# A change to a kernel

A Trainium2 kernel in raw Bass. Each change is traced through the code before it is run; then its result is given, and at the end why.

## The inputs

The reference program's inputs, by name, type and shape:

~~~text
L0_attn_u: float32 [8, 512, 256]
L0_attn_in_proj_w: float32 [1552, 256]
L0_attn_conv_w: float32 [1024, 1, 4]
L0_attn_conv_b: float32 [1024]
L0_attn_dt_bias: float32 [8]
L0_attn_A_log: float32 [8]
L0_attn_D: float32 [8]
L0_attn_fc_D_w: float32 [8, 512]
L0_attn_norm_w: float32 [512]
L0_attn_out_proj_w: float32 [256, 512]
L0_ffn_Wr: float32 [256, 8]
L0_ffn_br: float32 [8]
L0_ffn_W1: float32 [8, 256, 1024]
L0_ffn_b1: float32 [8, 1024]
L0_ffn_W2: float32 [8, 1024, 256]
L0_ffn_b2: float32 [8, 256]
L1_attn_Wq: float32 [256, 256]
L1_attn_Wk: float32 [256, 256]
L1_attn_Wv: float32 [256, 256]
L1_attn_Wo: float32 [256, 256]
L1_attn_W_down_kv: float32 [256, 64]
L1_attn_W_up_k: float32 [64, 256]
L1_attn_W_up_v: float32 [64, 256]
L1_ffn_router_w: float32 [8, 256]
L1_ffn_router_b: float32 [8]
L1_ffn_experts_inter: float32 [7, 256, 1024]
L1_ffn_experts_out: float32 [7, 1024, 256]
~~~

## The kernel

This version passes the check below. Parts that the changes do not touch are left out, as marked.

~~~python
from contextlib import ExitStack
import concourse.bass as bass
from concourse import mybir
F32 = mybir.dt.float32
I32 = mybir.dt.int32
BF16 = mybir.dt.bfloat16
ALU = mybir.AluOpType
ACT = mybir.ActivationFunctionType
AX_X = mybir.AxisListType.X
P = 128
D = 256
KD = D // P
BATCH, SEQ = 8, 512
TOK = BATCH * SEQ
NT = TOK // P
CPB = SEQ // P
# ... lines 17 to 20 left out
FT = DFF // P
DI = 512
DS = 128
NH = 8
HD = DI // NH
CONV = DI + 4 * DS
CT = CONV // P
TAPS = 4
# ... lines 29 to 34 left out
HW = D // AH
# ... lines 36 to 55 left out
    def sem(self, name):
        self.sems.append(self.nc.alloc_semaphore(name=f"{self.name}_{name}"))
        return self.sems[-1]
class Chain:
    def __init__(self, eng, sem, turn=0, per_turn=0, start=0):
        self.eng, self.sem, self.base, self.n, self.per_turn = eng, sem, turn * per_turn + start, 0, per_turn
    def link(self, ins):
        self.n += 1
        ins.then_inc(self.sem, 1)
    def wait(self):
        self.eng.wait_ge(self.sem, self.base + self.n)
    def step(self, ins):
        self.link(ins)
        self.wait()
# ... lines 70 to 77 left out
    C.before = kept.enter_context(nc.sbuf_tensor("before", [P, P], F32))
    C.after = kept.enter_context(nc.sbuf_tensor("after", [P, P], F32))
# ... lines 80 to 97 left out
def normalise(nc, C, name, x_d, w_d, width, logits, xn_all, xT_d=None, xT_all=None, merge=None):
    NR = 4
    with Space(nc, name) as s:
# ... lines 101 to 132 left out
        with nc.Block() as block:
# ... lines 134 to 236 left out
            def _(act):
                def copy(b):
                    act.wait_ge(turned, b + 1)
                    if merge is None and b >= NR:
                        act.wait_ge(xT_kept[b % NR], b // NR * 16)
                        act.wait_ge(projected, b - NR + 1)
                    at = b if merge else b % NR
                    for k in range(KD):
                        nc.scalar.copy(xT[:, at, k], psT[b % 2][k][:]).then_inc(xT_ready, 1)
                def copy_products(b):
# ... lines 247 to 249 left out
                    nc.scalar.copy(lT[:, b % 2], psL[b % 2][0:width, :]).then_inc(lT_ready, 1)
                for n in range(BATCH + 1):
                    if n < BATCH:
                        copy(n)
                    if n:
                        copy_products(n - 1)
class Places:
# ... lines 257 to 274 left out
    def count(self, nc, pool):
# ... lines 276 to 280 left out
    def scale(self, nc, pool, choice):
        pool.wait_ge(self.counted, 4)
        wide = [P, NT, self.columns]
        for k in range(self.picks):
            pool.wait_ge(self.hot, k + 1)
            for value, scale in zip(range(self.values), (self.token, choice.weight[k])):
                nc.gpsimd.tensor_tensor(self.valued[:, k, :, value], self.hot_column[:, k],
                                        scale[:].unsqueeze(2).to_broadcast(wide), ALU.mult).then_inc(self.in_column, 1)
# ... lines 289 to 464 left out
def time_steps(nc, C, logits, dt_bias_bc, a_log_bc, dt, a, a_rows_d):
    N2 = 2 * NH
    with Space(nc, "steps") as s:
# ... lines 468 to 490 left out
        with nc.Block() as block:
# ... lines 492 to 506 left out
            def _(act):
# ... lines 508 to 510 left out
                nc.scalar.activation(u[:], mag[:], ACT.Exp, scale=-1.0).then_inc(exped, 1)
# ... lines 512 to 542 left out
def mamba(nc, C, xT_d, x_d, w, dt, a, a_rows_d, out_d, choice, places):
# ... lines 544 to 552 left out
    with Space(nc, "mamba") as s:
# ... lines 554 to 556 left out
        w_fcd = s.sb("w_fcd", [P, DI // P, NH])
        taps = s.sb("taps", [P, CT, TAPS])
        conv_b = s.sb("conv_b", [P, CT])
        d_bc = s.sb("d_bc", [P, NH])
# ... lines 561 to 569 left out
        ab = s.sb("ab", [P, 2, CPB, NH])
        dtb = s.sb("dtb", [P, 2, CPB, NH])
        fac = s.sb("fac", [P, 3, 2, CPB, NH])
        dtdec = s.sb("dtdec", [P, 2, CPB, NH])
        fd = s.sb("fd", [P, CPB, NH])
        xdd = s.sb("xdd", [P, 2, DI])
        state = s.sb("state", [P, 2, CPB, DI])
        scaled = s.sb("scaled", [P, 2, DI])
        am = s.sb("am", [P, NA, 1 + NH * P + 1])
        begin = s.sb("begin", [P, 2, NH, P])
        L = s.sb("L", [P, NL, NH, P])
        xdt = s.sb("xdt", [P, 2, DI])
        xfd = s.sb("xfd", [P, 2, DI])
        yo = s.sb("yo", [P, 2, DI])
        y = s.sb("y", [P, 2, DI])
        sq = s.sb("sq", [P, DI])
        ssum = s.sb("ssum", [P, CPB])
        var = s.sb("var", [P, CPB])
        rstd = s.sb("rstd", [P, CPB])
        yT = s.sb("yT", [P, 2, DI // P, P])
        x = s.sb("x", [P, CPB, D])
        o = s.sb("o", [P, CPB, D])
        psA = [s.psum(f"psA{j}", [P, 512]) for j in range(2)]
        psS = [s.psum(f"psS{j}", [P, 4, P]) for j in range(2)]
        psG = s.psum("psG", [P, 512])
        psY = s.psum("psY", [P, DI])
        psO = [s.psum(f"psO{d}", [P, DI]) for d in range(2)]
        psC = [ps[:].rearrange("p a b -> p (a b)") for ps in psS] + [psY[:], psA[0][:]]
        gT = [ps[:, 0:2] for ps in psS]
        sums = psG[:, 256:448]
        fd_ps = psG[:, 448:480].rearrange("p (c h) -> p c h", c=CPB)
        tri = [C.before, C.after]
        table = Places(s, "table", 1, L0_TILES, 1)
        psP = psG[:, 0:L0_TILES]
        conv_in = s.sem("conv_in")
        weights_in = s.sem("weights_in")
        xT_in = s.sem("xT_in")
        x_in = s.sem("x_in")
        out_stored = s.sem("out_stored")
        padded = s.sem("padded")
        diag_ready = s.sem("diag_ready")
        wout_ready = s.sem("wout_ready")
        bank_ready = s.sem("bank_ready")
        conv_made = s.sem("conv_made")
        tap0 = s.sem("tap0")
        conv_done = s.sem("conv_done")
        xc_ready = s.sem("xc_ready")
        z_ready = s.sem("z_ready")
        tok_ready = s.sem("tok_ready")
        ab_ready = s.sem("ab_ready")
        sums_ready = s.sem("sums_ready")
        fac_ready = s.sem("fac_ready")
        dtdec_ready = s.sem("dtdec_ready")
        fd_done = s.sem("fd_done")
        fd_ready = s.sem("fd_ready")
# ... lines 625 to 630 stand in the diff
        decayed = s.sem("decayed")
        g_ready = s.sem("g_ready")
        L_ready = s.sem("L_ready")
        xdt_ready = s.sem("xdt_ready")
        diag_used = s.sem("diag_used")
        off_ready = s.sem("off_ready")
        off_scaled = s.sem("off_scaled")
        xfd_ready = s.sem("xfd_ready")
        y_read = s.sem("y_read")
        summed = s.sem("summed")
        gated = s.sem("gated")
        squared = s.sem("squared")
        var_ready = s.sem("var_ready")
        rstd_ready = s.sem("rstd_ready")
        yT_ready = s.sem("yT_ready")
        o_ready = s.sem("o_ready")
        chain = s.sem("chain")
        def drained(eng, i, use):
            last = use - 2
            if last < BT_AT:
                eng.wait_ge(conv_done, (i + 1) * CT)
            elif last < TAIL_AT:
                eng.wait_ge(tok_ready, i * (2 + CPB) + last - BT_AT + 1)
            elif (last - TAIL_AT) % 2 == 0:
                eng.wait_ge(yT_ready, i * CPB + (last - TAIL_AT) // 2 + 1)
            else:
                eng.wait_ge(o_ready, i * CPB + (last - TAIL_AT) // 2 + 1)
        def heads(ap):
            return ap.unsqueeze(2).to_broadcast([P, NH, HD])
        def by_head(ap):
            return ap.rearrange("p (h e) -> p h e", h=NH)
        with nc.Block() as block:
            @block.sync
            def _(sp):
                sp.dma_start(w_in[:], w["in_T"].rearrange("(k p) n -> p k n", p=P)[:, :, 0:DI + CONV]).then_inc(conv_in, 16)
                sp.dma_start(xT[:], xT_d[:, 0:SEQ].rearrange("(k p) t -> p k t", p=P)).then_inc(xT_in, 16)
                sp.dma_start(taps[:], w["taps"]).then_inc(conv_in, 16)
                sp.dma_start(conv_b[:], w["conv_b"]).then_inc(conv_in, 16)
                sp.dma_start(w_out[:], w["out_T"].rearrange("(k p) n -> p k n", p=P)).then_inc(weights_in, 16)
                sp.dma_start(norm_w[:], w["norm_col"]).then_inc(weights_in, 16)
                sp.dma_start(w_fcd[:], w["fcd_T"].rearrange("(k p) n -> p k n", p=P)).then_inc(weights_in, 16)
                sp.dma_start(d_bc[:], w["d_bc"]).then_inc(weights_in, 16)
                sp.dma_start(d_col[:], w["d_col"]).then_inc(weights_in, 16)
                sp.wait_ge(padded, 1)
                def decay_rows(v):
                    i, u = divmod(v, U)
                    if v >= NA:
                        sp.wait_ge(decayed, v - NA + 1)
                    row = ((i * CPB + u // 2) * 2 + u % 2) * NH
                    sp.dma_start(am[:, v % NA, 1:1 + NH * P],
                                 a_rows_d[row:row + NH, :].rearrange("h t -> (h t)").unsqueeze(0).to_broadcast([P, NH * P])
                                 ).then_inc(am_in[v % NA], 16)
                for i in range(BATCH):
                    if i:
                        sp.wait_ge(bank_ready, (i - 1) * USES + BT_AT)
# ... lines 686 to 700 left out
            def _(pe):
# ... lines 702 to 704 left out
                def conv(i, n, not_first=True):
# ... lines 706 to 710 left out
                    elif n == 2:
                        pe.wait_ge(y_read, i * CPB)
                    elif n == 3:
                        if not_first:
                            pe.wait_ge(yT_ready, i * CPB - 1)
                    else:
                        pe.wait_ge(conv_done, i * CT + n - 3)
                        if n == 7:
                            pe.wait_ge(yT_ready, i * CPB)
                    for k in range(KD):
                        mm = nc.tensor.matmul(psC[n % 4], w_in[:, k, DI + m * P:DI + (m + 1) * P], xT[:, k],
                                              start=(k == 0), stop=(k == KD - 1))
                    mm.then_inc(conv_made, 1)
                def turn(i, ahead):
                    for t in range(CPB):
                        if t < 2:
                            pe.wait_ge(off_scaled, i * 6)
                        else:
                            pe.wait_ge(z_ready, i * CPB + t - 1)
                        for k in range(KD):
                            mm = nc.tensor.matmul(psO[t % 2][:], xT[:, k, t * P:(t + 1) * P], w_in[:, k, 0:DI],
                                                  start=(k == 0), stop=(k == KD - 1))
                        mm.then_inc(bank_ready, 1)
                    pe.wait_ge(ab_ready, i + 1)
                    for q in range(3):
                        for d in range(2):
                            lhs = C.ones if q == 2 else tri[d] if q == 0 else tri[1 - d]
                            at = (q * 2 + d) * CPB * NH
                            mm = nc.tensor.matmul(sums[:, at:at + CPB * NH], lhs[:], ab[:, d], start=True, stop=True)
                    mm.then_inc(sums_ready, 1)
                    pe.wait_ge(xc_ready, i * CT + 4)
                    for d in range(2):
                        use = BT_AT + d
                        drained(pe, i, use)
                        if d == 1:
                            pe.wait_ge(o_ready, i * CPB)
                        for t in range(CPB):
                            mm = nc.tensor.transpose(psA[use % 2][:, t * P:(t + 1) * P],
                                                     xc[:, 4 + 2 * d, 1 + t * P:1 + (t + 1) * P], C.ident[:])
                        mm.then_inc(bank_ready, 1)
                    pe.wait_ge(xc_ready, (i + 1) * CT)
                    for t in range(CPB):
                        use = XT_AT + t
                        drained(pe, i, use)
                        for m in range(DI // P):
                            mm = nc.tensor.transpose(psA[use % 2][:, m * P:(m + 1) * P],
                                                     xc[:, m, 1 + t * P:1 + (t + 1) * P], C.ident[:])
                        mm.then_inc(bank_ready, 1)
                    pe.wait_ge(fac_ready, i + 1)
                    for t in range(CPB):
                        for m in range(DI // P):
                            mm = nc.tensor.matmul(fd_ps[:, t], xc[:, m, 1 + t * P:1 + (t + 1) * P], w_fcd[:, m],
                                                  start=(m == 0), stop=(m == DI // P - 1))
                    mm.then_inc(fd_done, 1)
                    def grow(k):
                        for d in range(2):
# ... lines 767 to 774 stand in the diff
                    def products(t):
                        pe.wait_ge(L_ready, i * U + (2 * t - 2 if t >= 2 else 0))
                        for e in range(2):
                            lo = t * P + (0 if e == 0 else 2)
                            mm = nc.tensor.matmul(gT[t % 2][:, e], xc[:, 4 + 2 * e, 1 + t * P:1 + (t + 1) * P],
                                                  xc[:, 5 + 2 * e, lo:lo + P], start=True, stop=True)
                        mm.then_inc(g_ready, 1)
                    def diagonal(u):
                        t, d = u // 2, u % 2
                        if d == 0:
                            pe.wait_ge(y_read, i * CPB + t)
                            pe.wait_ge(near_ready, i + 1)
                            for m in range(DI // P):
                                nc.tensor.matmul(psY[:, m * P:(m + 1) * P], near[:, m, t * P:(t + 1) * P], d_diag[:, m],
                                                 start=(m == 0), stop=False, skip_group_check=True)
                        pe.wait_ge(L_ready, i * U + u + 1)
                        pe.wait_ge(xdt_ready, i * U + u + 1)
                        for h in range(NH):
                            mm = nc.tensor.matmul(psY[:, h * HD:(h + 1) * HD], L[:, u % NL, h], xdt[:, u % 2, h * HD:(h + 1) * HD],
# ... lines 794 to 800 stand in the diff
                            nc.tensor.matmul(psO[d][:], xc[:, 5 + 2 * d, lo:lo + P], state[:, d, t],
                                             start=True, stop=True).then_inc(off_ready, 1)
                    def turn_tile(t, after_conv=False):
                        use = TAIL_AT + 2 * t
                        if after_conv:
                            pe.wait_ge(conv_done, (i + 1) * CT + 4)
                        else:
                            drained(pe, i, use)
                        pe.wait_ge(gated, i * CPB + t + 1)
                        for m in range(DI // P):
                            mm = nc.tensor.transpose(psA[use % 2][:, m * P:(m + 1) * P], y[:, t % 2, m * P:(m + 1) * P], C.ident[:])
                        mm.then_inc(bank_ready, 1)
                    def output(t):
                        use = TAIL_AT + 2 * t
                        drained(pe, i, use + 1)
                        pe.wait_ge(yT_ready, i * CPB + t + 1)
                        for m in range(DI // P):
                            mm = nc.tensor.matmul(psA[(use + 1) % 2][:, 0:D], yT[:, t % 2, m], w_out[:, m],
                                                  start=(m == 0), stop=(m == DI // P - 1))
                        mm.then_inc(bank_ready, 1)
                    products(0)
                    grow(0)
                    products(1)
                    grow(1)
                    grow(2)
                    diagonal(0)
                    for u in range(2, U + 1):
                        if u % 2 == 0 and 4 <= u < U:
                            products(u // 2)
                        diagonal(u - 1)
                        if u in (4, 6):
                            turn_tile(u // 2 - 2)
                            output(u // 2 - 2)
                    turn_tile(CPB - 2)
                    if ahead:
                        for n in range(4):
                            conv(i + 1, n)
                    output(CPB - 2)
                    if ahead:
                        conv(i + 1, 4)
                        conv(i + 1, 5)
                    turn_tile(CPB - 1, ahead)
                    if ahead:
                        conv(i + 1, 6)
                    output(CPB - 1)
                    if ahead:
                        conv(i + 1, 7)
                for n in range(CT):
                    conv(0, n, n != 3)
                    if n in (3, 5):
                        table.multiply(nc, pe, psP, 0, (n + 1) // 2)
                pe.wait_ge(weights_in, 5 * 16)
                pe.wait_ge(diag_ready, DI // P)
                pe.wait_ge(wout_ready, DI // P)
                pe.wait_ge(table.read, 1 + table.values)
                with pe.Fori(0, BATCH - 1) as b:
                    turn(b, True)
                turn(BATCH - 1, False)
            @block.scalar
            def _(act):
                act.wait_ge(conv_in, 3 * 16)
                act.wait_ge(padded, 1)
                def silu(i, n):
                    act.wait_ge(conv_done, i * CT + n + 1)
                    if n == 0:
                        act.wait_ge(diag_used, i * U)
                        act.wait_ge(off_ready, i * 6)
                        act.wait_ge(near_ready, i)
                    nc.scalar.activation(xc[:, ORDER[n], 1:1 + SEQ], acc[:, n % 4], ACT.Silu).then_inc(xc_ready, 1)
                def first_tap(i, n):
                    m = ORDER[n]
                    act.wait_ge(conv_made, i * CT + n + 1)
                    if n >= 4:
                        act.wait_ge(xc_ready, i * CT + n - 3)
                    else:
                        act.wait_ge(xc_ready, i * CT)
                    nc.scalar.activation(acc[:, n % 4], psC[n % 4], ACT.Identity, bias=conv_b[:, m:m + 1],
                                         scale=taps[:, m, TAPS - 1:TAPS]).then_inc(tap0, 1)
                def squares(i, t):
                    act.wait_ge(gated, i * CPB + t + 1)
                    if t == 0:
                        act.wait_ge(rstd_ready, i * CPB)
                    act.wait_ge(squared, i * CPB + t)
                    nc.scalar.activation(sq[:], y[:, t % 2], ACT.Square, accum_out=ssum[:, t:t + 1]).then_inc(squared, 1)
                    act.wait_ge(squared, i * CPB + t + 1)
                    nc.scalar.activation(var[:, t:t + 1], ssum[:, t:t + 1], ACT.Copy, bias=EPS, scale=1.0 / DI).then_inc(var_ready, 1)
                def turned_tile(i, t):
                    act.wait_ge(bank_ready, i * USES + TAIL_AT + 2 * t + 1)
                    if t >= 2:
                        act.wait_ge(bank_ready, i * USES + TAIL_AT + 2 * (t - 2) + 2)
                    else:
                        act.wait_ge(bank_ready, i * USES)
                    nc.scalar.copy(yT[:, t % 2], psA[(TAIL_AT + 2 * t) % 2][:].rearrange("p (m t) -> p m t", m=DI // P)).then_inc(yT_ready, 1)
                def batch(i, ahead):
                    for t in range(CPB):
                        if t == 2:
                            silu(i, CT - 2)
                            silu(i, CT - 1)
                        act.wait_ge(bank_ready, i * USES + Z_AT + t + 1)
                        if t == 0:
                            act.wait_ge(gated, i * CPB)
                        nc.scalar.activation(zs[:, t], psO[t % 2][:], ACT.Silu).then_inc(z_ready, 1)
                    act.wait_ge(sums_ready, i + 1)
                    act.wait_ge(off_scaled, i * 6)
                    nc.scalar.activation(fac[:].rearrange("p a b c h -> p (a b c h)"), sums, ACT.Exp).then_inc(fac_ready, 1)
                    for d in range(2):
                        act.wait_ge(bank_ready, i * USES + BT_AT + d + 1)
                        act.wait_ge(grown, i * 6)
                        nc.scalar.copy(Bl[:, d], psA[(BT_AT + d) % 2][:].rearrange("p (t n) -> p t n", t=CPB)).then_inc(tok_ready, 1)
                    for t in range(CPB):
                        act.wait_ge(bank_ready, i * USES + XT_AT + t + 1)
# ... lines 912 to 920 stand in the diff
                    if ahead:
                        first_tap(i + 1, 1)
                        first_tap(i + 1, 2)
                        first_tap(i + 1, 3)
                        silu(i + 1, 0)
                        silu(i + 1, 1)
                        first_tap(i + 1, 4)
                        first_tap(i + 1, 5)
                        silu(i + 1, 2)
                        silu(i + 1, 3)
                    turned_tile(i, CPB - 1)
                    if ahead:
                        first_tap(i + 1, 6)
                        first_tap(i + 1, 7)
                        silu(i + 1, 4)
                        silu(i + 1, 5)
                for n in range(CT):
                    first_tap(0, n)
                    if n % 2 == 1 and n >= 3:
                        silu(0, n - 3)
                        silu(0, n - 2)
                with act.Fori(0, BATCH - 1) as i:
                    batch(i, True)
                batch(BATCH - 1, False)
            @block.gpsimd
            def _(pool):
                table.count(nc, pool)
                nc.gpsimd.memset(xc[:, :, 0:1], 0.0)
                nc.gpsimd.memset(xc[:, :, XW - 1:XW], 0.0)
                nc.gpsimd.memset(am[:, :, 0:1], 0.0)
                nc.gpsimd.memset(am[:, :, 1 + NH * P:], 0.0).then_inc(padded, 1)
                table.scale(nc, pool, choice)
                nc.gpsimd.memset(begin[:], 0.0).then_inc(begun, 1)
                pool.wait_ge(begun, 1)
                nc.gpsimd.affine_select(out=begin[:, 0], in_=begin[:, 0], compare_op=ALU.not_equal, fill=1.0,
                                        base=-1, pattern=[[0, NH], [1, P]], channel_multiplier=-1).then_inc(begun, 1)
                nc.gpsimd.affine_select(out=begin[:, 1], in_=begin[:, 1], compare_op=ALU.not_equal, fill=1.0,
                                        base=-1, pattern=[[0, NH], [-1, P]], channel_multiplier=1).then_inc(begun, 1)
                with pool.Fori(0, BATCH) as i:
                    def rms(t):
                        pool.wait_ge(var_ready, i * CPB + t + 1)
                        nc.gpsimd.tensor_tensor(rstd[:, t:t + 1], var[:, t:t + 1], C.half[:, 0:1], ALU.pow).then_inc(rstd_ready, 1)
                    pool.wait_ge(dtdec_ready, i + 1)
                    pool.wait_ge(tok_ready, (i + 1) * (2 + CPB))
                    for k in range(CPB - 1):
                        for d in range(2):
                            n = 2 * k + d
                            t = k if d == 0 else CPB - 1 - k
                            if n >= 2:
                                pool.wait_ge(grown, i * 6 + n - 1)
                            else:
                                pool.wait_ge(grown, i * 6)
                            nc.gpsimd.tensor_tensor(by_head(xdd[:, d]), by_head(xl[:, t]), heads(dtdec[:, d, t]), ALU.mult).then_inc(xdd_ready, 1)
                    for u in range(U):
                        t, d = u // 2, u % 2
# ... lines 976 to 979 left out
                        nc.gpsimd.tensor_tensor(by_head(xdt[:, u % 2]), by_head(xl[:, t]), heads(dtb[:, d, t]), ALU.mult).then_inc(xdt_ready, 1)
                        if d == 0:
# ... lines 982 to 984 left out
                            nc.gpsimd.tensor_tensor(by_head(xfd[:, t % 2]), by_head(xl[:, t]), heads(fd[:, t]), ALU.mult).then_inc(xfd_ready, 1)
# ... lines 986 to 990 left out
            def _(dve):
# ... lines 992 to 999 left out
                    for m in range(DI // P):
                        v.tensor_scalar(d_diag[:, m], C.ident[:], d_col[:, m:m + 1], None, ALU.mult).then_inc(diag_ready, 1)
                        v.tensor_scalar(w_out[:, m], w_out[:, m], norm_w[:, m:m + 1], None, ALU.mult).then_inc(wout_ready, 1)
                CONV_LINKS = CT * 2
                LINKS = CONV_LINKS + 2 * (CPB - 2) + CPB - 2
                def steps_of(i):
                    dve.wait_ge(sums_ready, i)
                    dve.wait_ge(xdt_ready, i * U)
                    for d in range(2):
                        v.tensor_copy(dtb[:, d], dt[:, bass.ds(i * CPB, CPB), d * NH:(d + 1) * NH])
                        cp = v.tensor_copy(ab[:, d], a[:, bass.ds(i * CPB, CPB), d * NH:(d + 1) * NH])
                    cp.then_inc(ab_ready, 1)
                def other_taps(c, i, n):
                    dve.wait_ge(tap0, i * CT + n + 2)
                    for j in range(1, TAPS):
                        for q in (n, n + 1):
                            ins = v.scalar_tensor_tensor(
                                out=acc[:, q % 4, j:SEQ], in0=psC[q % 4][:, 0:SEQ - j],
                                scalar=taps[:, ORDER[q], TAPS - 1 - j:TAPS - j], in1=acc[:, q % 4, j:SEQ],
                                op0=ALU.mult, op1=ALU.add)
                            if j < TAPS - 1:
                                c.link(ins)
                            else:
                                ins.then_inc(conv_done, 1)
                        if j < TAPS - 1:
                            c.wait()
                def batch(i, ahead):
                    c = Chain(dve, chain, i, LINKS, CONV_LINKS)
                    def products_of(u):
                        t, d = u // 2, u % 2
                        if u >= NL:
                            dve.wait_ge(diag_used, i * U + u + 1 - NL)
                        else:
                            dve.wait_ge(diag_used, i * U)
                        dve.wait_ge(am_in[u % NA], (i * (U // NA) + u // NA + 1) * 16)
                        at = 0 if d == 0 else 2
                        back = -1 if d else 1
                        v.tensor_tensor_scan(L[:, u % NL].rearrange("p h t -> p (h t)")[:, ::back],
                                             am[:, u % NA, at:at + NH * P][:, ::back],
                                             begin[:, d].rearrange("p h t -> p (h t)")[:, ::back], 0.0,
                                             ALU.mult, ALU.add).then_inc(decayed, 1)
                    for u in range(NL):
                        products_of(u)
                    dve.wait_ge(ab_ready, i + 1)
                    dve.wait_ge(fac_ready, i + 1)
                    dve.wait_ge(xdd_ready, i * 6)
                    v.tensor_tensor(dtdec[:], dtb[:], fac[:, 1], ALU.mult).then_inc(dtdec_ready, 1)
                    dve.wait_ge(xc_ready, (i + 1) * CT)
                    dve.wait_ge(diag_used, i * U)
                    v.tensor_tensor(near[:], xc[:, 0:DI // P, 0:SEQ], xc[:, 0:DI // P, 2:2 + SEQ], ALU.add).then_inc(near_ready, 1)
                    dve.wait_ge(fd_done, i + 1)
                    dve.wait_ge(xfd_ready, i * CPB)
                    v.tensor_tensor(fd[:], fd_ps, d_bc[:].unsqueeze(1).to_broadcast([P, CPB, NH]), ALU.add).then_inc(fd_ready, 1)
                    def grow(k):
                        for d in range(2):
# ... lines 1055 to 1083 stand in the diff
                        dve.wait_ge(xfd_ready, i * CPB + t + 1)
                        if t >= 2:
                            dve.wait_ge(bank_ready, i * USES + TAIL_AT + 2 * (t - 2) + 1)
                            dve.wait_ge(squared, i * CPB + t - 1)
                        else:
                            dve.wait_ge(bank_ready, i * USES)
                            dve.wait_ge(squared, i * CPB)
                        v.tensor_tensor(y[:, b], psY[:], xfd[:, b], ALU.add).then_inc(y_read, 1)
                        dve.wait_ge(y_read, i * CPB + t + 1)
                        dve.wait_ge(off_scaled, i * 6 + [1, 3, 5, 6][t])
                        if 0 < t < CPB - 1:
                            c.step(v.tensor_tensor(yo[:, 0], yo[:, 0], yo[:, 1], ALU.add))
                        v.tensor_tensor(y[:, b], y[:, b], yo[:, 1 if t == 0 else 0], ALU.add).then_inc(summed, 1)
                        dve.wait_ge(summed, i * CPB + t + 1)
                        v.tensor_tensor(y[:, b], y[:, b], zs[:, t], ALU.mult).then_inc(gated, 1)
                    def outputs(t):
                        dve.wait_ge(bank_ready, i * USES + TAIL_AT + 2 * t + 2)
                        dve.wait_ge(rstd_ready, i * CPB + t + 1)
                        if t == 0:
                            dve.wait_ge(x_in, (i + 1) * 16)
                            dve.wait_ge(out_stored, i * 16)
# ... lines 1105 to 1119 stand in the diff
                            products_of(u + NL - 1)
                        if u >= 5 and u % 2 == 1:
                            outputs((u - 5) // 2)
                    if ahead:
                        steps_of(i + 1)
                        other_taps(c, i + 1, 0)
                    outputs(CPB - 2)
                    if ahead:
                        other_taps(c, i + 1, 2)
                        other_taps(c, i + 1, 4)
                    outputs(CPB - 1)
                    if ahead:
                        other_taps(c, i + 1, 6)
                        c.end()
                steps_of(0)
                start = Chain(dve, chain)
                for n in range(0, CT, 2):
                    other_taps(start, 0, n)
                own_weights()
                table.take(nc, dve, psP, places)
                with dve.Fori(0, BATCH - 1) as i:
                    batch(i, True)
                batch(BATCH - 1, False)
def one_expert_each(nc, C, w1_d, b1_col, w2_d, b2_bc, tile_expert, xn_d, places, ys_d):
    N = L0_TILES
    W2N = FT * D
    HALF = FT // 2
    NX, NY, NW = 12, 12, 4
    with Space(nc, "ffn0") as s:
        w1 = s.sb("w1", [P, NW, KD, DFF])
        w2 = s.sb("w2", [P, NE * W2N])
        b1 = s.sb("b1", [P, NE * FT])
        b2 = s.sb("b2", [P, NE * D])
        xs = s.sb("xs", [P, NX, D])
        xT = s.sb("xT", [P, 2, KD, P])
        hT = s.sb("hT", [P, 2, FT, P])
        y = s.sb("y", [P, NY, D])
        marked = s.sb("marked", [P, NE])
        psX = s.psum("psX", [P, KD, P])
        psH = [[s.psum(f"psH{b}{hf}", [P, HALF, P]) for hf in range(2)] for b in range(2)]
        psY = [s.psum(f"psY{b}", [P, D]) for b in range(2)]
        b1_in = s.sem("b1_in")
        w1_in = [s.sem(f"w1_in{b}") for b in range(NW)]
        w2_loaded = [s.sem(f"w2_loaded{e}") for e in range(NE)]
        w2_in = s.sem("w2_in")
        xs_in = [s.sem(f"xs_in{b}") for b in range(NX)]
        x_turned = s.sem("x_turned")
        xT_ready = s.sem("xT_ready")
        up_done = s.sem("up_done")
        low_ready = s.sem("low_ready")
        high_ready = s.sem("high_ready")
        down_done = s.sem("down_done")
        y_ready = s.sem("y_ready")
        y_put = [s.sem(f"y_put{b}") for b in range(NY)]
        with nc.Block() as block:
# ... lines 1175 to 1257 left out
            def _(act):
                def x_out(j):
# ... lines 1260 to 1262 left out
                    nc.scalar.copy(xT[:, j % 2], psX[:]).then_inc(xT_ready, 1)
                def relu(j):
# ... lines 1265 to 1268 left out
                    for q in range(HALF):
                        ins = nc.scalar.activation(hT[:, j % 2, q], psH[j % 2][0][:, q], ACT.Relu, bias=b1[:, bass.ds(at * FT + q, 1)])
                    ins.then_inc(low_ready, 1)
# ... lines 1272 to 1278 left out
            def _(dve):
                v = nc.vector
                def relu(j):
# ... lines 1282 to 1285 left out
                    for q in range(HALF):
                        ins = v.tensor_scalar(hT[:, j % 2, HALF + q], psH[j % 2][1][:, q], b1[:, bass.ds(at * FT + (HALF + q), 1)], 0.0,
                                              ALU.add, ALU.max)
                    ins.then_inc(high_ready, 1)
# ... lines 1290 to 1336 left out
def project(nc, C, xT, w, qp_d, kp_d, v_d, first, choice, places):
    with Space(nc, "proj") as s:
# ... lines 1339 to 1373 left out
        with nc.Block() as block:
# ... lines 1375 to 1453 left out
            def _(act):
                def take_latent(b):
# ... lines 1456 to 1458 left out
                    nc.scalar.copy(latT[:, b % 2], psL[b % 2][0:LAT, :]).then_inc(lat_ready, 1)
                def take_high(j, b):
# ... lines 1461 to 1463 left out
                    nc.scalar.copy(parts[:, j, b % 2, 0], qk[:, j, b % 2]).then_inc(high[j], 1)
                def take_mid(j, b):
                    act.wait_ge(rest_ready[j], b + 1)
                    nc.scalar.copy(parts[:, j, b % 2, 1], rest[:, j, b % 2]).then_inc(mid[j], 1)
                def keep_v(b, g):
# ... lines 1469 to 1471 left out
                    nc.scalar.copy(vals[:, b % 2, 2 * g:2 * g + 2, :], psV[g][:]).then_inc(v_ready, 1)
                take_latent(0)
                act.wait_ge(first.dist_ready, 2)
                nc.scalar.activation(first.decay[:], first.dist[:], ACT.Exp, scale=-DECAY).then_inc(first.decay_ready, 1)
# ... lines 1476 to 1488 left out
            def _(dve):
                v = nc.vector
                def take(j, b):
# ... lines 1492 to 1495 left out
                    for m in range(KD):
                        ins = v.tensor_scalar(qk[:, j, b % 2, m], psQK[j][m][:], (1.0 / 16.0, 1.0)[j], None, ALU.mult)
                    ins.then_inc(taken[j], 1)
# ... lines 1499 to 1535 left out
            def _(pool):
                nc.gpsimd.iota(far[:], pattern=[[-1, first.FAR + SEQ]], base=first.FAR, channel_multiplier=1).then_inc(first.counted, 1)
                table.count(nc, pool)
                table.scale(nc, pool, choice)
def attend_and_experts(nc, C, first, w1_d, w2_d, xn_d, passed, places, out_d):
# ... lines 1541 to 1589 left out
    with Space(nc, "att") as s:
# ... lines 1591 to 1611 left out
        psO = s.psum("psO", [P, SEQ])
# ... lines 1613 to 1655 left out
        with nc.Block() as block:
# ... lines 1657 to 1738 left out
            def _(pe):
# ... lines 1740 to 1755 left out
                def mix(of, k):
# ... lines 1757 to 1764 left out
                    for j in range(QUAD):
                        mm = nc.tensor.matmul(psO[STRIP * j:STRIP * (j + 1), :],
# ... lines 1767 to 1786 left out
                def bank_free(i):
                    if i:
# ... lines 1789 to 1791 left out
                        elif kind == "up":
# ... lines 1793 to 1812 left out
                def job(i):
# ... lines 1814 to 1817 left out
                    elif kind == "up":
# ... lines 1819 to 1836 left out
            def _(act):
# ... lines 1838 to 1848 left out
                def copy(n):
                    h, t = divmod(n, CPB)
                    act.wait_ge(turned, n + 1)
                    if h >= HEADS_T:
                        act.wait_ge(mixed, (h - HEADS_T) // QUAD + 1)
                    nc.scalar.copy(pT[:, h % HEADS_T, :, t * P:(t + 1) * P],
                                   bank_of("turn", n)[:].rearrange("p (k q) -> p k q", k=CPB)).then_inc(pT_ready, 1)
                def copy_spread(of):
# ... lines 1857 to 1859 left out
                    nc.scalar.copy(spread[:, of % 2], bank_of("spread", of)[:]).then_inc(spread_ready, 1)
                def take_job(i):
                    kind, e, k = JOBS[i]
                    if kind == "turn":
                        act.wait_ge(x_turned, e * KD + k + 1)
                        act.wait_ge(up_done, e * FT)
                        nc.scalar.copy(xT[:, k], psF[:]).then_inc(xT_ready, 1)
                    elif kind == "up":
# ... lines 1868 to 1870 left out
                for n in range(-SCORE, LAST):
                    if 0 <= n + EXP < N:
                        exp(n + EXP)
                    if 0 <= n < N:
                        copy(n)
# ... lines 1876 to 1880 left out
            def _(dve):
# ... lines 1882 to 1899 left out
                def spread_values(b):
# ... lines 1901 to 1903 left out
                    heads = first.v[:].rearrange("p c (h i e) -> p c h i e", i=2, e=HW)
                    vec.tensor_copy(v[:, b % 2, :, :, 0, 0:HW], heads[:, :, :, 0])
                    vec.tensor_copy(v[:, b % 2, :, :, 1, HW:STRIP], heads[:, :, :, 1]).then_inc(v_spread, 1)
# ... lines 1907 to 1916 left out
                def normalise_heads(of):
# ... lines 1918 to 1921 left out
                    vec.tensor_tensor(oT[:, of % OCTETS], psO[:], spread[:, of % 2], ALU.mult).then_inc(oT_ready, 1)
# ... lines 1923 to 1961 left out
def build(nc, a, out_d):
# ... lines 1963 to 1969 left out
    N2 = 2 * NH
# ... lines 1971 to 2011 left out
def kernel(**inputs):
# ... lines 2013 to 2021 left out
    arrays = {
# ... lines 2023 to 2031 left out
        "d_col": column(np.repeat(g["L0_attn_D"], HD)),
# ... lines 2033 to 2051 left out
~~~

## The check

Each version is built for the chip and then run in the instruction-level simulator with its race detector on. The run must end, and the outputs must be finite and agree with the reference within bounds. A version can fail by a data race, a semaphore race, a deadlock, NaN or inf, wrong values, a read of memory that it has not written, or a refusal by the build. The simulator fills memory that was never written with NaN and refuses most reads of bytes that still belong to an earlier tile.

## Change 1, to the kernel above

~~~diff
--- before.py
+++ after.py
@@ -625,6 +625,7 @@
         near_ready = s.sem("near_ready")
         xdd_ready = s.sem("xdd_ready")
         grown = s.sem("grown")
+        state_begun = s.sem("state_begun")
         state_ready = s.sem("state_ready")
         am_in = [s.sem(f"am_in{k}") for k in range(NA)]
         begun = s.sem("begun")
@@ -767,8 +768,10 @@
                             n = 2 * k + d
                             t = k if d == 0 else CPB - 1 - k
                             pe.wait_ge(xdd_ready, i * 6 + n + 1)
-                            if n >= 2:
-                                pe.wait_ge(state_ready, i * 6 + n - 1)
+                            if n >= 4:
+                                pe.wait_ge(state_ready, i * 4 + n - 3)
+                            elif n >= 2:
+                                pe.wait_ge(state_begun, i * 2 + n - 1)
                             else:
                                 pe.wait_ge(z_ready, (i + 1) * CPB)
                             nc.tensor.matmul(psO[d][:], Bl[:, d, t], xdd[:, d], start=True, stop=True).then_inc(grown, 1)
@@ -794,7 +797,7 @@
                                                   start=False, stop=(d == 1), skip_group_check=True)
                         mm.then_inc(diag_used, 1)
                         if (d == 0 and t > 0) or (d == 1 and t < CPB - 1):
-                            pe.wait_ge(state_ready, (i + 1) * 6)
+                            pe.wait_ge(state_ready, (i + 1) * 4)
                             done = [2 * (t - 1) if t > 1 else 0, 2 * t][d]
                             pe.wait_ge(off_scaled, i * 6 + done)
                             lo = t * P + (0 if d == 0 else 2)
@@ -912,9 +915,30 @@
                         act.wait_ge(xdt_ready, i * U)
                         act.wait_ge(xfd_ready, i * CPB)
                         nc.scalar.copy(xl[:, t], psA[(XT_AT + t) % 2][:]).then_inc(tok_ready, 1)
-                    for t in range(CPB - 1):
-                        squares(i, t)
-                        turned_tile(i, t)
+                    for d in range(2):
+                        act.wait_ge(grown, i * 6 + d + 1)
+                        if d == 0:
+                            act.wait_ge(off_ready, i * 6)
+                        nc.scalar.copy(state[:, d, 1 if d == 0 else CPB - 2], psO[d][:]).then_inc(state_begun, 1)
+                    def off(t, d, count):
+                        act.wait_ge(off_ready, i * 6 + count + 1)
+                        act.wait_ge(summed, i * CPB + t)
+                        for h in range(NH):
+                            ins = nc.scalar.activation(yo[:, d, h * HD:(h + 1) * HD], psO[d][:, h * HD:(h + 1) * HD], ACT.Copy,
+                                                       scale=fac[:, 0, d, t, h:h + 1])
+                        ins.then_inc(off_scaled, 1)
+                    off(0, 1, 0)
+                    off(1, 0, 1)
+                    off(1, 1, 2)
+                    squares(i, 0)
+                    turned_tile(i, 0)
+                    off(2, 0, 3)
+                    off(2, 1, 4)
+                    squares(i, 1)
+                    turned_tile(i, 1)
+                    off(3, 0, 5)
+                    squares(i, 2)
+                    turned_tile(i, 2)
                     if ahead:
                         first_tap(i + 1, 0)
                     squares(i, CPB - 1)
@@ -1055,29 +1079,18 @@
                             n = 2 * k + d
                             t = k if d == 0 else CPB - 1 - k
                             to = t + 1 if d == 0 else t - 1
-                            if n == 0:
-                                dve.wait_ge(off_ready, i * 6)
-                            if k:
-                                dve.wait_ge(state_ready, i * 6 + n - 1)
-                                c.step(v.tensor_tensor(by_head(scaled[:, d]), by_head(state[:, d, t]), heads(fac[:, 2, d, t]), ALU.mult))
+                            if k == 1:
+                                dve.wait_ge(state_begun, i * 2 + d + 1)
+                            else:
+                                dve.wait_ge(state_ready, i * 4 + d + 1)
+                            c.step(v.tensor_tensor(by_head(scaled[:, d]), by_head(state[:, d, t]), heads(fac[:, 2, d, t]), ALU.mult))
                             dve.wait_ge(grown, i * 6 + n + 1)
-                            if k:
-                                v.tensor_tensor(state[:, d, to], scaled[:, d], psO[d][:], ALU.add).then_inc(state_ready, 1)
-                            else:
-                                v.tensor_copy(state[:, d, to], psO[d][:]).then_inc(state_ready, 1)
+                            v.tensor_tensor(state[:, d, to], scaled[:, d], psO[d][:], ALU.add).then_inc(state_ready, 1)
                     def decays(u):
                         t, d = u // 2, u % 2
                         dve.wait_ge(g_ready, i * CPB + t + 1)
                         dve.wait_ge(decayed, i * U + u + 1)
                         v.tensor_tensor(L[:, u % NL], L[:, u % NL], gT[t % 2][:, d].unsqueeze(1).to_broadcast([P, NH, P]), ALU.mult).then_inc(L_ready, 1)
-                    def off(u, count):
-                        t, d = u // 2, u % 2
-                        if (d == 0 and t > 0) or (d == 1 and t < CPB - 1):
-                            dve.wait_ge(off_ready, i * 6 + count + 1)
-                            dve.wait_ge(summed, i * CPB + t)
-                            v.tensor_tensor(by_head(yo[:, d]), by_head(psO[d][:]), heads(fac[:, 0, d, t]), ALU.mult).then_inc(off_scaled, 1)
-                            return count + 1
-                        return count
                     def finish(t):
                         b = t % 2
                         dve.wait_ge(diag_used, i * U + 2 * t + 2)
@@ -1105,15 +1118,12 @@
                         v.scalar_tensor_tensor(out=o[:, t], in0=psA[(TAIL_AT + 1) % 2][:, 0:D], scalar=rstd[:, t:t + 1],
                                                in1=x[:, t], op0=ALU.mult, op1=ALU.add).then_inc(o_ready, 1)
                     decays(0)
-                    grow(0)
                     decays(1)
                     grow(1)
                     grow(2)
-                    count = 0
                     for u in range(1, U + 1):
                         if 1 < u < U:
                             decays(u)
-                        count = off(u - 1, count)
                         if u >= 2 and u % 2 == 0:
                             finish(u // 2 - 1)
                         if u + NL - 1 < U:
~~~

### Trace

**Step 1. The diff, hunk by hunk.**
- Hunk 1 adds semaphore `state_begun`.
- Hunk 2, PE `grow`: the wait before reuse of `psO[d]` becomes `state_begun` for n = 2, 3 and `state_ready`, base `i * 4`, for n = 4, 5.
- Hunk 3, PE `diagonal`: `state_ready` target becomes `(i + 1) * 4`.
- Hunk 4, ACT: copies `psO[d]` to `state[:, 0, 1]` and `state[:, 1, 2]`. A new `off` writes `yo[:, d]` from `psO[d]` in eight pieces scaled by `fac`, interleaved with `squares` and `turned_tile`.
- Hunk 5, DVE `grow`: the k = 0 case goes; `off_ready` wait goes; waits rebased. DVE `off` goes.
- Hunk 6: the calls `grow(0)`, `count` and `off` go.

**Step 2. State counts.** CPB is 4, so DVE runs `grow(1)` and `grow(2)`, two `state_ready` increments each, four per batch. ACT makes two `state_begun` increments per batch. For i = 0: PE n = 2 waits `state_begun` 1, n = 3 waits 2, n = 4 waits `state_ready` 1, n = 5 waits 2. Batch 3: `state_begun` 7 and 8, `state_ready` 13 and 14, and the off matmuls wait for 16. Batch 7: 15, 16, 29, 30, 32. Each target equals the increment that marks the last reader of that `psO[d]`. All printed uses of `state_ready` are rebased. Pool lines 976 to 979, 982 to 984, 986 to 989 and others are left out, and nothing is claimed about them.

**Step 3. State indices.** For k = 1, d = 0, t = 1 and `state[:, 0, 1]` is read; ACT wrote index `1 if d == 0`. For d = 1, t = 2 and ACT wrote `CPB - 2` = 2. DVE then writes `state[0, 2]` and `state[1, 1]`; k = 2 reads exactly these after `state_ready, i * 4 + d + 1` and writes `state[0, 3]` and `state[1, 0]`. The off matmuls read d = 0 with t = 1..3 and d = 1 with t = 0..2, all written. PE waits only `state_ready` for ACT's two tiles; DVE incremented it after its own wait on `state_begun`, so the order carries over.

**Step 4. Can state be overwritten while the previous batch reads it?** DVE lost its `off_ready, i * 6` wait. ACT has it at d = 0 before the copy, and DVE's first write into `state` follows `state_begun, i * 2 + 1`. The old DVE reads of `state` precede `state_ready`, which PE awaits before the off matmuls that raise `off_ready`. Closed.

**Step 5. DVE `scaled` and the chain.** `c.step` runs four times in `grow`, as k = 0 never had one, and twice in `finish`: LINKS still adds `2 * (CPB - 2) + CPB - 2` = 6. `scaled[:, d]` is rewritten at k = 2 after `state_ready`, d + 1, which marks its k = 1 reader done. The Trainium skill's vector page says that back-to-back execution does not protect a read-after-write; here `c.step` waits and the `state_ready` wait stands between.

**Step 6. Off order.** PE raises `off_ready` at u = 1, 2, 3, 4, 5, 6, that is (0,1), (1,0), (1,1), (2,0), (2,1), (3,0). ACT calls `off(0,1,0)`, `off(1,0,1)`, `off(1,1,2)`, `off(2,0,3)`, `off(2,1,4)`, `off(3,0,5)`. Tiles and counts match. PE's next write into psO[0] for (2,0) waits `off_scaled` 2, covering (1,0); (3,0) waits 4, covering (2,0); (1,1) waits 2, covering (0,1); (2,1) waits 4, covering (1,1), which is third. The first uses, (0,1) and (1,0), follow `state_ready, (i + 1) * 4`, after DVE's last `psO` reads. The next batch's gate matmuls wait `off_scaled, i * 6`. No two engines share a psO bank at once.

**Step 7. Does one increment cover eight activations?** `ins.then_inc(off_scaled, 1)` sits on the last. The PSUM page states that the ScalarE queue is strict FIFO and that an engine-attached update fires at instruction completion, so the last piece finishes after the others. The eight pieces write disjoint 64-column ranges and depend on each other in nothing.

**Step 8. `yo` hazards.** `finish(0)` reads `yo[1]` after `off_scaled` 1; `off(1,1)` rewrites it after `summed` 1. `finish(1)` waits 3, adds `yo[1]` into `yo[0]` with a chain wait, then reads `yo[0]` and raises `summed` to 2; `off(2,0)` and `off(2,1)` wait for 2. `finish(2)` waits 5, then `off(3,0)` waits `summed` 3; `finish(3)` waits 6. Across batches `off(0,1)` waits `summed, i * 4`, which follows every old read. Nothing is open.

**Step 9. `fac` on both sides.** ACT now reads `fac[:, 0]` as a scale pointer, and ACT wrote it. The off matmuls come after PE's `fac_ready, i + 1`, so `off_ready` implies the Exp completed. For the next overwrite ACT waits `off_scaled, i * 6`. That semaphore is no longer raised by DVE; do DVE's reads of `fac[:, 2]` stay covered? They precede `state_ready` 4, then PE's off matmul, `off_ready`, ACT. The `fac[:, 1]` read comes earlier on DVE and raises `dtdec_ready`, which Pool needs before `xdd`, which PE needs before `grow`. Covered.

**Step 10. Operand legality.** `fac[:, 0, d, t, h:h + 1]` is [P, 1] F32; the ScalarE page allows a per-partition scale pointer, and reads PSUM and writes SBUF. `Copy` with default bias is an immediate bias. The copy to `state` is [P, 512] from one 512-column bank. No shape disagrees, and one added semaphore leaves the space total alone.

**Step 11. Does ACT's new program order lock?** The state copies stand after the `xl` copies, so Pool's `tok_ready, (i + 1) * 6` is met, `xdd` 1 and 2 come, PE `grow(0)` runs, ACT copies, PE `grow(1)` goes. DVE's `decays(0)` and `decays(1)` need only `g_ready` 1, raised by `products(0)` before `grow(0)`.
Next: `off(0,1)` after diagonal 1; `finish(0)` raises `summed` 1; diagonal 2 needs `decays(2)`, before `finish(0)`; `off(1,0)` gives `off_scaled` 2; diagonal 3 needs that and `decays(3)`; `off(1,1)` gives 3. `squares(0)` has `gated` 1; `turn_tile(0)` follows diagonal 3, so `turned_tile(0)` runs and PE `output(0)` proceeds.

**Step 12. The middle and the end.** Diagonal 4 follows `output(0)`; `finish(1)` needs `off_scaled` 3, already given, and raises `summed` 2, so `off(2,0)` runs. DVE's `decays(5)` precedes `outputs(0)`, whose `rstd` comes from `squares(0)`. Diagonal 5 needs `off_scaled` 4; `off(2,1)` gives 5. `squares(1)` has `gated` 2, `turned_tile(1)` follows PE `turn_tile(1)`, `output(1)` ends, diagonal 6 raises `off_ready` 6. `finish(2)` needs 5 and `squared` 1, both there; `off(3,0)` goes on `summed` 3. `squares(2)`, `turned_tile(2)`, then `finish(3)` needs 6, `squared` 2 and diagonal 7, whose `decays(7)` precedes `outputs(1)`. The tail beginning with `first_tap(i + 1, 0)` keeps its position. No cycle appears.

**Step 13. Weighing.** No fault was found in the printed lines. The riskiest new access is ACT's write of `yo[:, d]` while DVE may still read it, closed by `act.wait_ge(summed, i * CPB + t)`; the next is the state write, closed by `act.wait_ge(off_ready, i * 6)`. The forecast is that this version passes, with a residual doubt for a `state_ready` wait in an unseen line.

Verdict before the run: it passes the check (chance of passing: 91 in 100).

### Result

The version passed the check. It also gave the right result on a Trainium2 chip.

## Why change 1 passed

A near version failed with a semaphore race:

~~~text
SemaphoreRace: DVE (I-2377) increments semaphore 130:mamba_state_ready from 2 to 3 and is not ordered after PE (I-1163)'s wait for it >= 2, which can be met by Activation (I-1809) (incremented it to 2) and also by this update: on hardware the wait may pass after either.
~~~

From that version to this one:

~~~diff
--- before.py
+++ after.py
@@ -626,4 +626,5 @@
         xdd_ready = s.sem("xdd_ready")
         grown = s.sem("grown")
+        state_begun = s.sem("state_begun")
         state_ready = s.sem("state_ready")
         am_in = [s.sem(f"am_in{k}") for k in range(NA)]
@@ -768,6 +769,8 @@
                             t = k if d == 0 else CPB - 1 - k
                             pe.wait_ge(xdd_ready, i * 6 + n + 1)
-                            if n >= 2:
-                                pe.wait_ge(state_ready, i * 6 + n - 1)
+                            if n >= 4:
+                                pe.wait_ge(state_ready, i * 4 + n - 3)
+                            elif n >= 2:
+                                pe.wait_ge(state_begun, i * 2 + n - 1)
                             else:
                                 pe.wait_ge(z_ready, (i + 1) * CPB)
@@ -795,5 +798,5 @@
                         mm.then_inc(diag_used, 1)
                         if (d == 0 and t > 0) or (d == 1 and t < CPB - 1):
-                            pe.wait_ge(state_ready, (i + 1) * 6)
+                            pe.wait_ge(state_ready, (i + 1) * 4)
                             done = [2 * (t - 1) if t > 1 else 0, 2 * t][d]
                             pe.wait_ge(off_scaled, i * 6 + done)
@@ -917,5 +920,5 @@
                         if d == 0:
                             act.wait_ge(off_ready, i * 6)
-                        nc.scalar.copy(state[:, d, 1 if d == 0 else CPB - 2], psO[d][:]).then_inc(state_ready, 1)
+                        nc.scalar.copy(state[:, d, 1 if d == 0 else CPB - 2], psO[d][:]).then_inc(state_begun, 1)
                     def off(t, d, count):
                         act.wait_ge(off_ready, i * 6 + count + 1)
@@ -1077,5 +1080,8 @@
                             t = k if d == 0 else CPB - 1 - k
                             to = t + 1 if d == 0 else t - 1
-                            dve.wait_ge(state_ready, i * 6 + n - 1)
+                            if k == 1:
+                                dve.wait_ge(state_begun, i * 2 + d + 1)
+                            else:
+                                dve.wait_ge(state_ready, i * 4 + d + 1)
                             c.step(v.tensor_tensor(by_head(scaled[:, d]), by_head(state[:, d, t]), heads(fac[:, 2, d, t]), ALU.mult))
                             dve.wait_ge(grown, i * 6 + n + 1)
~~~

The place where the change could most easily have broken is the signal that a state tile is ready, because two engines now write `state`: ACT copies the first tile of each direction and DVE adds the later ones.

The near version let both raise `state_ready`. PE's wait for 2 before the n = 3 matmul was meant for ACT's second copy. DVE's n = 2 add needed only `state_ready` 1 and `grown` 3, neither of which requires that second copy. So DVE's update could supply the count of 2. The message states this: the wait can be met by Activation and also by the DVE update. PE could then write `psO[1]` while ACT was still reading it; that outcome was not run.

This version gives ACT its own semaphore with `.then_inc(state_begun, 1)`. PE waits `pe.wait_ge(state_begun, i * 2 + n - 1)` for n = 2, 3, and DVE waits `dve.wait_ge(state_begun, i * 2 + d + 1)` for k = 1. In the printed lines only DVE raises `state_ready`, in queue order, so each count names one tile.

The deciding rule comes from the message: a wait must not be reachable by an increment, other than those meant, that is ordered neither after the wait nor after the increments meant.

The trace in hindsight. The forecast was right. Step 2 decided it: it gave `state_begun` to ACT and `state_ready` to DVE and matched each `grow` target to the last reader. Its "Each target" is too wide for the off matmuls: their count of 4 per batch waits for all of DVE's adds, while the last `grow` reader of `psO[0]` is the third. It did not say that a shared semaphore would be ambiguous, and step 13 ranked the `yo` write highest, not this signal.

Step 11 is false at "need only `g_ready` 1": `decays` also has `dve.wait_ge(decayed, i * U + u + 1)`. Earlier `products_of` calls on DVE raise it, so the conclusion stands if the unprinted `NL` is at least 2.

Step 3's "PE waits only `state_ready`" overlooks that PE's `grow` has already waited for both `state_begun` counts; its conclusion stands. Steps 11 and 12 also rest on left-out Pool lines, including where `rms` is called. Step 10 guesses the builder's default bias. The result settles the doubt about an unseen `state_ready` wait for this check; the chip's right result is separate evidence.

To carry over. When part of a producer's work moves to a second engine, check each semaphore both would raise: if one engine's later increment can reach a count before the other's intended one, give each producer its own semaphore and rebase every wait.
